# A change to a kernel

A Trainium2 kernel in raw Bass. Each change is traced through the code before it is run; then its result is given, and at the end why.

## The inputs

From the reference program:

~~~python
kernel_name = 'mk_perceiver_d2_seqx_r8_da69f1'
~~~

The reference program's inputs, by name, type and shape:

~~~text
x: float32 [2, 128, 128]
ctx_1024: float32 [2, 2048, 128]
mask_Bx1xSxS2_ff0: float32 [2, 1, 128, 2048]
L0_xattn_wq: float32 [128, 16, 8]
L0_xattn_wk: float32 [128, 16, 8]
L0_xattn_wv: float32 [128, 16, 8]
L0_xattn_wo: float32 [16, 8, 128]
L0_attn_W_dq: float32 [64, 128]
L0_attn_W_uq: float32 [128, 64]
L0_attn_W_dkv: float32 [64, 128]
L0_attn_W_uk: float32 [128, 64]
L0_attn_W_uv: float32 [128, 64]
L0_attn_W_o: float32 [128, 128]
L0_ffn_W: float32 [8, 128, 128]
L0_ffn_b: float32 [8, 128]
L0_ffn_logits: float32 [8]
L0_ffn_u: float32 [8]
L1_xattn_Wq: float32 [128, 128]
L1_xattn_Wk: float32 [128, 128]
L1_xattn_Wv: float32 [128, 128]
L1_xattn_Wo: float32 [128, 128]
L1_xattn_bo: float32 [128]
L1_attn_attn_w: float32 [384, 128]
L1_attn_attn_b: float32 [384]
L1_attn_out_w: float32 [128, 128]
L1_attn_out_b: float32 [128]
L1_ffn_router_weight: float32 [16, 128]
L1_ffn_e_bias: float32 [16]
L1_ffn_gate_w: float32 [16, 64, 128]
L1_ffn_up_w: float32 [16, 64, 128]
L1_ffn_down_w: float32 [16, 128, 64]
L1_ffn_sh_gate_w: float32 [128, 128]
L1_ffn_sh_up_w: float32 [128, 128]
L1_ffn_sh_down_w: float32 [128, 128]
~~~

## The kernel

This version passes the check below. Parts that the changes do not touch are left out, as marked.

~~~python
from contextlib import ExitStack
import numpy as np
import concourse.bass as bass
from concourse import mybir
F32 = mybir.dt.float32
BF16 = mybir.dt.bfloat16
U16 = mybir.dt.uint16
U32 = mybir.dt.uint32
I32 = mybir.dt.int32
ALU = mybir.AluOpType
ACT = mybir.ActivationFunctionType
AX = mybir.AxisListType
P = 128
B = 2
H = 16
HD = P // H
SK = 2048
NP = H // 2
NN = NP * B
KB = SK // P
PARTS = 3
SLOTS = [(0, 0), (0, 1), (0, 2), (1, 0), (1, 1), (2, 0)]
K_TIMES = [sum(kp == part for kp, _ in SLOTS) for part in range(PARTS)]
HR = len(SLOTS) * HD
HOFF = 64
VW = 17
VP = 32
U = 4
E = 16
FB = E * 64 // P
FB1 = FB + 1
GROUPS = 4
SCALE = float(HD) ** -0.5
BIG = 3.0e38
BIGHALF = 2.0e38
EPS = 1e-5
ROUTED_SCALE = 2.5
# ... lines 38 to 56 stand in the diff
        sems = {}
        def S(name):
            if name not in sems:
                sems[name] = ctx.enter_context(nc.semaphore(name))
            return sems[name]
        bank = ctx.enter_context(nc.psum_tensor("bank", [P, 8, 512], F32))
        kscr = nc.dram_tensor("k_scratch", (2, B, PARTS, H, HD, SK), BF16, kind="Internal").ap()
        wA = sb("wA", [P, PK_A_W])
        wB = sb("wB", [P, PK_B_W])
        wC = sb("wC", [64, PK_C_W])
# ... lines 67 to 70 left out
        selq = sb("selq", [P, PARTS * NP * P], BF16)
        rep = sb("rep", [E, FB * P])
        ident_b = sb("ident_b", [P, P], BF16)
        two_ident = sb("two_ident", [P, 2, P])
        kparts = sb("kparts", [P, PARTS, B * SK], BF16)
        k_rest = [sb(f"k_rest{i}", [P, 512]) for i in range(2)]
        v_all = [sb(f"v_all{l}", [P, NP, B, KB, VW]) for l in range(2)]
        kpair = [sb(f"kpair{i}", [P, SK], BF16) for i in range(U)]
# ... lines 79 to 99 left out
        rstd = sb("rstd", [P, B])
        xn = sb("xn", [P, B, P])
# ... lines 102 to 112 stand in the diff
        attT = sb("attT", [P, B * P])
        w_g = sb("w_g", [P, P])
# ... lines 115 to 137 left out
        r_mr2 = sb("r_mr2", [P, B, E])
        r_sum = sb("r_sum", [P, B])
# ... lines 140 to 146 stand in the diff
            return wA[:, PK_A[k]:PK_A[k] + w]
        def B_(k, w=P):
            return wB[:, PK_B[k]:PK_B[k] + w]
        def C_(k):
            return wC[:, PK_C[k]:PK_C[k] + P]
        def R_(k, w=P):
            return wR[0:1, PK_R[k]:PK_R[k] + w]
        ident = A_("ident")
        ones_row = R_("ones")
        sel_o = B_("sel_o", 18).rearrange("p (a c) -> p a c", a=2)
        WK = [A_("wk0"), B_("wk1")]
        WV = [A_("wv0"), B_("wv1")]
        WQ = [A_("wq0"), B_("wq1")]
        WO = [A_("wo0"), B_("wo1")]
# ... lines 161 to 167 stand in the diff
        @block.sync
        def _(sp):
            sp.dma_start(wA[:, :], packA).then_inc(S("in_A"), 16)
# ... lines 171 to 178 stand in the diff
                    for kp in range(PARTS):
                        sp.dma_start(kscr[l, b, kp, :, :, :],
                                     kparts[:, kp, b * SK:(b + 1) * SK]).then_inc(S(f"k_stored{b}"), 16)
            def load_k(l, p, b, u):
                for a in range(2):
                    row = a * HOFF
                    for kp in range(PARTS):
                        times = K_TIMES[kp]
                        src = kscr[l, b, kp, bass.ds(p * 2 + a, 1), :, :].rearrange("h d t -> (h d) t")
                        src = src.unsqueeze(0).to_broadcast([times, HD, SK])
                        sp.dma_start(kpair[u][row:row + times * HD, :], src).then_inc(S(f"k_loaded{u}"), 16)
                        row += times * HD
            def cross_k(l):
                for b in range(B):
                    sp.wait_ge(S(f"k_stored{b}"), 16 * PARTS * (l + 1))
                for n in range(3):
                    if l:
                        sp.wait_ge(S("b_done"), 8 * (NN * l + n - 3))
                    load_k(l, n // B, n % B, n)
                with sp.Fori(0, 3) as i:
                    for u in range(U):
                        sp.wait_ge(S("b_done"), i * 32 + (8 * (NN * l + u) + 1))
# ... lines 201 to 208 stand in the diff
            store_k(1)
            sp.wait_ge(S("idx"), 1)
            idx = sp.value_load(gidx[0:1, 0:1], min_val=0, max_val=7)
            sp.dma_start(wsel[:, :], ffnW[bass.ds(idx, 1), :, :]).then_inc(S("in_sel"), 16)
            sp.dma_start(bsel[:, :], ffnb[bass.ds(idx, 1), :]).then_inc(S("in_sel"), 16)
            cross_k(1)
            sp.wait_ge(S("y_ready"), 2)
            sp.dma_start(out.rearrange("b t d -> t b d"), x).then_inc(S("out_done"), 16)
            sp.wait_ge(S("out_done"), 16)
        @block.gpsimd
        def _(pool):
# ... lines 220 to 225 stand in the diff
            def prep_k(l, c):
                pool.wait_ge(S("k_mid"), 8 * l + c + 1)
                cols = slice(c * 512, (c + 1) * 512)
                pool.tensor_tensor(kparts[:, 2, cols], k_rest[c % 2][:, :], kparts[:, 1, cols], ALU.subtract) \
                    .then_inc(S("k_low"), 1)
            def cross_v(l):
# ... lines 232 to 234 left out
                def one(n, pp, u):
                    pool.wait_ge(S("pv_done"), n * 4 + (C_PV + 4 * NN * l - 4))
                    pool.tensor_copy(vpair[u % 2][:, :, 0:VW], pp).then_inc(S("v_pair"), 1)
                vl = v_all[l][:, :, :, :, :].rearrange("p a b k w -> p (a b k w)")
                with pool.Fori(0, 4) as i:
                    for u in range(U):
                        W = KB * VW
# ... lines 242 to 267 stand in the diff
            cross_v(1)
            norm("n4")
            causal(1)
            norm("n5")
            for f in range(FB):
                pool.wait_ge(S("f_inner"), f + 1)
                pool.wait_ge(S("f_weight"), f // 2 + 1)
                pool.tensor_tensor(f_h[:, f, :], f_h[:, f, :], f_c[:, f, :], ALU.mult).then_inc(S("f_scaled"), 1)
# ... lines 276 to 288 stand in the diff
                ins.then_inc(S("act_link"), 1)
                act.wait_ge(S("act_link"), chain[0])
            def copy(dst, src, scale=1.0):
                return act.activation(dst, src, ACT.Copy, scale=scale)
            def prep_k(l, c):
                k = 8 * l + c
                act.wait_ge(S("k_proj"), k + 1)
                if l and c % 4 == 0:
                    act.wait_ge(S(f"k_stored{c // 4}"), 16 * PARTS)
                copy(kparts[:, 0, c * 512:(c + 1) * 512], bank[:, k_bank(l, c), :]).then_inc(S("k_high"), 1)
            def prep_v(l, c):
                act.wait_ge(S("v_proj"), 8 * l + c + 1)
                b, kb = c // 4, (c % 4) * 4
                copy(v_all[l][:, :, b, kb:kb + 4, 0:16].rearrange("p a k w -> p k a w"),
                     bank[:, v_bank(l, c), :].rearrange("p (k a w) -> p k a w", k=4, a=NP)).then_inc(S("v_copied"), 1)
            def norm(ph):
                act.wait_ge(S(f"{ph}_xnTp"), 1)
                copy(xnT[:, :], bank[:, 0, 0:256]).then_inc(S(f"{ph}_xnT"), 1)
            def query(l):
                act.wait_ge(S("q_proj"), l + 1)
                copy(q_f[:, :], bank[:, 1, 0:256], SCALE).then_inc(S("q_f"), 1)
                act.wait_ge(S("q_f"), l + 1)
                copy(q_parts[:, 0, :], q_f[:, :]).then_inc(S("q_high"), 1)
            def cross(l):
                g0 = NN * l
                def put_q(dst):
                    copy(dst[0:64, 0:P], bank[0:64, 6, 0:P])
                    return copy(dst[64:P, P:2 * P], bank[64:P, 6, 0:P])
# ... lines 317 to 321 left out
                    put_q(q_exp[u % 2]).then_inc(S("qe_put"), 1)
# ... lines 323 to 329 stand in the diff
                        if j % 2 == 0:
                            act.wait_ge(S("pv_done"), n * 4 + (C_PV + 4 * g0 + j // 2 - 1))
                        act.activation(probs[:, j % 4, :], bank[:, 4 + j % 2, :], ACT.Exp) \
                            .then_inc(S("exp_done"), 1)
                        if j == 1 and qm:
# ... lines 335 to 340 stand in the diff
                    if n == 2:
# ... lines 342 to 344 left out
                with act.Fori(0, 3) as i:
                    for u in range(U):
# ... lines 347 to 363 stand in the diff
                def p_copy(w):
                    act.wait_ge(S("p_trans"), 8 * l + w + 1)
                    copy(pT[:, w, :], bank[:, w % 2, :]).then_inc(S("p_copied1"), 1)
# ... lines 367 to 385 stand in the diff
            act.wait_ge(S("gum_shift"), 1)
# ... lines 387 to 403 stand in the diff
                prep_v(1, c)
            norm("n2")
            for c in range(3, 6):
                prep_v(1, c)
            norm("n3")
# ... lines 409 to 412 left out
            norm("n4")
# ... lines 414 to 425 left out
            copy(combT[:, :], bank[0:E, 2, 0:256]).then_inc(S("combT"), 1)
# ... lines 427 to 433 left out
        def _(dve):
            chain = [0]
            def link(ins):
                chain[0] += 1
                ins.then_inc(S("dve_link"), 1)
                dve.wait_ge(S("dve_link"), chain[0])
            V = nc.vector
            for i in range(2):
# ... lines 442 to 444 left out
                V.memset(v_all[i][:, :, :, :, VW - 1:VW], 1.0).then_inc(S("v_zero"), 1)
# ... lines 446 to 452 stand in the diff
            V.memset(r_top4[:, :, :], BIG).then_inc(S("pv_done"), C_PV)
            dve.wait_ge(S("pv_done"), C_PV)
            def norm(ph, between=()):
                for b in range(B):
                    last = V.bn_stats(st[:, b, :], x[:, b, :])
                link(last)
                for b in range(B):
                    last = V.bn_aggr(mv[:, b, :], st[:, b, :])
                link(last)
                V.tensor_scalar(ve[:, :], mv[:, :, 1], EPS, None, ALU.add).then_inc(S(f"{ph}_var"), 1)
                for c in between:
                    prep_k(1, c)
                dve.wait_ge(S(f"{ph}_y0"), 1)
                link(V.tensor_tensor(yt[:, :], y0[:, :], y0[:, :], ALU.mult))
                link(V.tensor_tensor(yt[:, :], yt[:, :], ve[:, :], ALU.mult))
                link(V.tensor_scalar(yt[:, :], yt[:, :], -0.5, 1.5, ALU.mult, ALU.add))
                link(V.tensor_tensor(rstd[:, :], yt[:, :], y0[:, :], ALU.mult))
                for b in range(B):
                    V.tensor_scalar(xn[:, b, :], x[:, b, :], mv[:, b, 0:1], rstd[:, b:b + 1],
                                    ALU.subtract, ALU.mult).then_inc(S(f"{ph}_xn"), 1)
            def prep_k(l, c):
                k = 8 * l + c
                cols = slice(c * 512, (c + 1) * 512)
                dve.wait_ge(S("k_high"), k + 1)
                if k >= 2:
                    dve.wait_ge(S("k_low"), k - 1)
                V.tensor_tensor(k_rest[c % 2][:, :], bank[:, k_bank(l, c), :], kparts[:, 0, cols], ALU.subtract) \
                    .then_inc(S("k_rest1"), 1)
                dve.wait_ge(S("k_rest1"), k + 1)
                V.tensor_copy(kparts[:, 1, cols], k_rest[c % 2][:, :]).then_inc(S("k_mid"), 1)
# ... lines 483 to 488 left out
            def cross(l):
                g0 = NN * l
                def maxima(n, u, w):
                    dve.wait_ge(S("a_done"), n * 4 + (4 * g0 + w + 1))
                    V.tensor_reduce(mx[u % 2][:, w // 2, w % 2:w % 2 + 1],
                                    bank[:, 2 * (w % 2):2 * (w % 2) + 2, :], AX.XY, ALU.max) \
                        .then_inc(S("max_done"), 1)
                def rows(n, u):
                    m3 = m_rows[u % 2][:, :].rearrange("q (a r) -> q a r", a=2)
                    dve.wait_ge(S("max_done"), n * 4 + (4 * g0 + 4))
# ... lines 499 to 501 left out
                    V.tensor_copy(m3[:, :, HR], negm[:, :]).then_inc(S("m_high"), 1)
                    dve.wait_ge(S("m_high"), n + (g0 + 1))
                    V.tensor_tensor(m3[:, :, HR + 1], negm[:, :], m3[:, :, HR], ALU.subtract) \
                        .then_inc(S("m_rows"), 1)
                def divide(n, u, off, b):
                    ps = bank[:, 6, 256:256 + 18].rearrange("p (a c) -> p a c", a=2)
                    dve.wait_ge(S("o_heads"), n + (17 * l + 1))
                    V.reciprocal(o_rec[:, :], ps[:, :, HD]).then_inc(S("o_rec"), 1)
                    dve.wait_ge(S("o_rec"), n + (17 * l + 1))
# ... lines 511 to 520 stand in the diff
                            divide(n, u, i * 32 + 16 * ((u + 1) // 2), (u + 1) % 2)
                for n in range(2):
                    for w in range(4):
                        maxima(n, n, w)
                    if n == 0:
                        rows(0, 0)
                with dve.Fori(0, 3) as i:
                    for u in range(U):
# ... lines 529 to 557 stand in the diff
                        .then_inc(S("s_max"), 1)
                def s_sub(w):
                    dve.wait_ge(S("s_max"), 8 * l + w + 1)
                    v = s_sb[:, w, :].rearrange("p (h k) -> p h k", h=4)
                    V.tensor_tensor(v, v, s_mx[:, w, :].unsqueeze(2).to_broadcast([P, 4, P]), ALU.subtract) \
                        .then_inc(S("s_sub"), 1)
                def p_copy(w):
                    dve.wait_ge(S("p_trans"), 8 * l + w + 1)
                    V.tensor_copy(pT[:, w, :], bank[:, w % 2, :]).then_inc(S("p_copied0"), 1)
                for w in range(8 + 4):
# ... lines 568 to 585 stand in the diff
                    dve.wait_ge(S("att_out"), 1)
                    link(V.tensor_tensor(x[:, :, :], bank[:, 4, 0:256].rearrange("p (b d) -> p b d", b=B), x[:, :, :],
                                         ALU.add))
            dve.wait_ge(S("in_R"), 16)
            link(V.tensor_reduce(gum[:, 34:35], R_("logits", 8), AX.X, ALU.max))
# ... lines 591 to 593 left out
            V.tensor_reduce(gum[:, 32:33], gum[:, 24:32], AX.X, ALU.add).then_inc(S("gum_sum"), 1)
            dve.wait_ge(S("gum_lse"), 1)
            link(V.tensor_scalar(gum[:, 36:44], gum[:, 16:24], gum[:, 33:34], None, ALU.subtract))
            dve.wait_ge(S("gum_ln"), 1)
            link(V.tensor_tensor(gum[:, 44:52], gum[:, 36:44], gum[:, 8:16], ALU.subtract))
            link(V.max(gum[:, 52:60], gum[:, 44:52]))
# ... lines 600 to 609 stand in the diff
            V.tensor_copy(w_gT[:, :], bank[:, 2, P:2 * P])
# ... lines 611 to 618 left out
            V.tensor_scalar(v_scratch(s_sb), mflat, 0.0, None, ALU.not_equal, ALU.add, accum_out=flag_f[:, 0:1]) \
                .then_inc(S("flag_rows"), 1)
# ... lines 621 to 627 stand in the diff
            link(V.tensor_tensor(x[:, :, :], bank[:, 1, 0:256].rearrange("p (b d) -> p b d", b=B), x[:, :, :], ALU.add))
            norm("n3")
            query(1)
            cross(1)
            norm("n4")
            self_attention(1)
            norm("n5")
            dve.wait_ge(S("r_exp"), 1)
            link(V.tensor_scalar(r_e[:, :, :], r_e[:, :, :], 1.0, None, ALU.add))
            link(V.reciprocal(r_sc[:, :, :], r_e[:, :, :]))
# ... lines 638 to 669 left out
            V.tensor_tensor(comb[:, :, :], r_mr2[:, :, :], r_sum[:, :].unsqueeze(2).to_broadcast([P, B, E]),
                            ALU.mult).then_inc(S("comb"), 1)
            for f in range(FB1 + 1):
                if f < FB1:
# ... lines 674 to 676 left out
                    V.scalar_tensor_tensor(f_a[:, f % 2, :], f_t[:, f, :], 1.0, bank[:, 3 + f % 4, 0:256],
                                           ALU.add, ALU.mult).then_inc(S("f_silu"), 1)
# ... lines 679 to 683 left out
            for b in range(B):
                dve.wait_ge(S("down_done"), 1)
                V.tensor_tensor(x[:, b, :], bank[:, b, 0:P], x[:, b, :], ALU.add).then_inc(S("y_ready"), 1)
        @block.tensor
        def _(pe):
            T = nc.tensor
            def mm(out_, lhsT, rhs, start=True, stop=True, **kw):
                return T.matmul(out_, lhsT=lhsT, rhs=rhs, start=start, stop=stop, **kw)
            def prep_k(l, c):
# ... lines 693 to 700 stand in the diff
                if l or c >= 2:
                    pe.wait_ge(S("v_copied"), k if l else k - 1)
                for i in range(4):
                    last = mm(bank[:, v_bank(l, c), i * P:(i + 1) * P],
                              ctxT_s[:, c * 512 + i * P:c * 512 + (i + 1) * P], WV[l])
                last.then_inc(S("v_proj"), 1)
            def norm(ph):
                for b in range(B):
                    pe.wait_ge(S(f"{ph}_xn"), b + 1)
                    last = T.transpose(bank[:, 0, b * P:(b + 1) * P], xn[:, b, :], ident)
                last.then_inc(S(f"{ph}_xnTp"), 1)
                pe.wait_ge(S(f"{ph}_xnT"), 1)
            def query(l):
                mm(bank[:, 1, 0:256], WQ[l], xnT[:, :]).then_inc(S("q_proj"), 1)
            def cross(l, masked):
# ... lines 716 to 729 left out
                def a_unit(n, u, w):
                    if w == 0:
                        pe.wait_ge(S("qm_put"), n + (g0 + 1))
                        pe.wait_ge(S(f"k_loaded{u % U}"), (n - u % U) * 24 + 96 * (g0 // U + 1))
                    if not (isinstance(n, int) and 4 * (n + g0) + w - 1 <= 0):
                        pe.wait_ge(S("max_done"), n * 4 + (4 * g0 + w - 1))
# ... lines 736 to 755 left out
                def pv_group(n, u, k):
                    if k == 0:
                        pe.wait_ge(S("v_pair"), n + (g0 + 1))
# ... lines 759 to 766 left out
                def heads(n, u):
                    pe.wait_ge(S("o_taken"), n + (17 * l + 1))
                    pe.wait_ge(S("o_div"), n + (17 * l + C_DIV))
                    for a in range(2):
                        last = mm(bank[:, 6, 256 + 9 * a:256 + 9 * (a + 1)], o_sb[(u + 1) % 2][:, a * P:(a + 1) * P],
                                  sel_o[:, a, :])
# ... lines 773 to 782 stand in the diff
                            pe.wait_ge(S("o_div"), n + (17 * l + C_DIV))
                            put_max(n + 3, p_of(i, u + 3), (u + 3) % 2)
                        if k:
                            pv_group(n, u, k - 1)
                        if k == 1 and qe:
                            pe.wait_ge(S("qm_put"), (n + (g0 + 4)) if qm else g0 + NN)
                            pe.wait_ge(S("o_div"), n + (17 * l + C_DIV))
                            put_exp(n + 1, p_of(i, u + 1), u + 1)
                        if k == 2:
                            pe.wait_ge(S("qe_put"), (n + (g0 + 2)) if qe else g0 + NN)
                            heads(n, u)
                    pv_group(n, u, 3)
# ... lines 795 to 803 left out
                with pe.Fori(0, 3) as i:
                    for u in range(U):
# ... lines 806 to 819 stand in the diff
                    if l:
                        last = mm(bank[:, 1 + b, 0:P], ones_row, R_("bo1"), start=False)
# ... lines 822 to 829 stand in the diff
                        last = mm(bank[:, 3, b * P:(b + 1) * P], ones_row, R_("bv"), start=False)
                last.then_inc(S("v_self"), 1)
# ... lines 832 to 842 stand in the diff
                        pe.wait_ge(S(f"p_copied{w % 2}"), 4 * l + w // 2)
                    for h in range(4):
                        last = T.transpose(bank[:, w % 2, h * P:(h + 1) * P], s_sb[:, w, h * P:(h + 1) * P], ident)
                    last.then_inc(S("p_trans"), 1)
# ... lines 847 to 872 stand in the diff
                    pe.wait_ge(S("attT"), 1)
                    for b in range(B):
                        mm(bank[:, 4, b * P:(b + 1) * P], attT[:, b * P:(b + 1) * P], B_("aoT"), stop=False)
# ... lines 876 to 888 stand in the diff
            pe.wait_ge(S("in_B"), 16)
            pe.wait_ge(S("in_C"), 16)
            mm(bank[:, 2, 0:P], C_("w_dq"), C_("w_uqT"))
            mm(bank[:, 2, P:2 * P], C_("w_uqT"), C_("w_dq"))
            mm(bank[0:64, 2, 2 * P:3 * P], B_("w_uv", 64), B_("w_oT")).then_inc(S("fold1"), 1)
            pe.wait_ge(S("fold1_c"), 1)
            mm(bank[:, 3, 0:P], C_("w_dkv"), v_eff[:, :])
            mm(bank[0:64, 3, P:2 * P], B_("w_uk", 64), w_gT[:, :]).then_inc(S("fold2"), 1)
            pe.wait_ge(S("fold2_c"), 1)
            mm(bank[:, 2, 0:P], C_("w_dkv"), k_effT[:, :]).then_inc(S("fold3"), 1)
            pe.wait_ge(S("fold3_c"), 1)
            pe.wait_ge(S("flag_rows"), 1)
            mm(bank[0:1, 3, 0:1], flag_f[:, 0:1], ones_col[:, :]).then_inc(S("flag_sum"), 1)
            pe.wait_ge(S("flag"), 1)
            pe.wait_ge(S("q_split"), 1)
# ... lines 904 to 917 stand in the diff
                prep_v(1, c)
            norm("n2")
            pe.wait_ge(S("in_sel"), 32)
            for b in range(B):
                mm(bank[:, 1, b * P:(b + 1) * P], xnT[:, b * P:(b + 1) * P], wsel[:, :], stop=False)
                last = mm(bank[:, 1, b * P:(b + 1) * P], ones_row, bsel[:, :], start=False)
# ... lines 924 to 939 left out
            mm(bank[:, 1, 64:64 + E], ones_row, R_("ebias", E)).then_inc(S("r_logits"), 1)
# ... lines 941 to 956 left out
            def down(f, first, final):
                pe.wait_ge(S("f_scaled"), f + 1) if f < FB else pe.wait_ge(S("f_inner"), FB1)
# ... lines 959 to 981 left out
def constants():
    one = np.uint16(0x3F80)
    selq = np.zeros((P, PARTS, NP, P), np.uint16)
    for h in range(H):
# ... lines 986 to 1011 stand in the diff
                            f["L0_xattn_wv"].reshape(P, P), f["L0_xattn_wo"].reshape(P, P), ident], axis=1)
    aw = f["L1_attn_attn_w"].reshape(H, 3, HD, P)
    ab = f["L1_attn_attn_b"].reshape(H, 3, HD)
    aq, ak, av = (aw[:, i].reshape(P, P).T for i in range(3))
# ... lines 1016 to 1022 stand in the diff
                            f["L1_ffn_e_bias"], np.ones(P, np.float32)])[None, :]
    down = np.concatenate([f["L1_ffn_down_w"].transpose(0, 2, 1).reshape(E * 64, P), f["L1_ffn_sh_down_w"].T], axis=0)
    packM = np.concatenate([f["L1_ffn_gate_w"].reshape(E * 64, P).T, f["L1_ffn_sh_gate_w"].T,
                            f["L1_ffn_up_w"].reshape(E * 64, P).T, f["L1_ffn_sh_up_w"].T,
# ... lines 1027 to 1033 stand in the diff
        a = np.ascontiguousarray(a)
        arrays["in_" + name] = a
        args.append(nc.dram_tensor("in_" + name, a.shape, mybir.dt.from_np(a.dtype), kind="ExternalInput").ap())
    out = nc.dram_tensor("out_0", (B, P, P), F32, kind="ExternalOutput").ap()
    perceiver_kernel(nc, *args, out)
    r = run_bass_kernel_spmd(nc, [arrays], core_ids=[0])
    return r.results[0]["out_0"]
~~~

## The check

Each version is built for the chip and then run in the instruction-level simulator with its race detector on. The run must end, and the outputs must be finite and agree with the reference within bounds. A version can fail by a data race, a semaphore race, a deadlock, NaN or inf, wrong values, a read of memory that it has not written, or a refusal by the build. The simulator fills memory that was never written with NaN and refuses most reads of bytes that still belong to an earlier tile.

## Change 1, to the kernel above

~~~diff
--- before.py
+++ after.py
@@ -38,19 +38,20 @@
 PK_A = dict(x=0, wq0=256, wk0=384, wv0=512, wo0=640, ident=768)
 PK_A_W = 896
 PK_B = dict(wk1=0, wv1=128, wq1=256, wo1=384, w_oT=512, w_uv=640, w_uk=704, aq=768, ak=896, av=1024,
-            aoT=1152, router=1280, hmask=1296, sel_o=1312, bq=1330, bk=1331)
-PK_B_W = 1332
+            aoT=1152, router=1280, hsel=1296, sel_o=1300, bq=1318, bk=1319)
+PK_B_W = 1320
 PK_C = dict(w_dq=0, w_uqT=128, w_dkv=256)
 PK_C_W = 384
 PK_R = dict(u=0, logits=8, bo1=16, bv=144, bout=272, ebias=400, ones=416)
 PK_R_W = 544
 PK_M = dict(gate=0, up=1152, down=2304)
 PK_M_W = 3456
-SA_PREP = {0: 3, 1: 4, 3: 5, 4: 6, 6: 7}
+K1_BANK = (0, 1, 2, 3, 4, 5, 4, 3)
+K1_UNIT = 2
 C_EXP = 4
 C_PV = 16
 C_DIV = 1
-def perceiver_kernel(nc, packA, packB, packC, packR, packM, ffnW, ffnb, mask, ctxT, selq_d, krows_d, rep_d, out):
+def perceiver_kernel(nc, packA, packB, packC, packR, packM, ffnW, ffnb, mask, ctxT, selq_d, rep_d, out):
     with ExitStack() as ctx:
         def sb(name, shape, dt=F32):
             return ctx.enter_context(nc.sbuf_tensor(name, shape, dt))
@@ -102,11 +103,12 @@
         xnT = sb("xnT", [P, B * P])
         qT = sb("qT", [P, B * P])
         kT = sb("kT", [P, B * P])
-        kflat = v_all[0][:, :, :, :, :].rearrange("p a b k w -> p (a b k w)")[:, 0:B * H * P]
-        kexp = kflat.rearrange("p (b h k) -> p b h k", b=B, h=H)
+        dead_v = v_all[0][:, :, :, :, :].rearrange("p a b k w -> p (a b k w)")
+        kexp = dead_v[:, 0:B * 4 * P].rearrange("p (b j k) -> p b j k", b=B, j=4)
+        v32 = dead_v[:, B * 4 * P:B * 4 * P + B * H * VP].rearrange("p (b h w) -> p b h w", b=B, h=H)
         s_sb = sb("s_sb", [P, 2 * 4, 512])
         pT = mask_s[:, :, :].rearrange("p b (w n) -> p (b w) n", n=512)
-        v9 = sb("v9", [P, B, H, HD + 1])
+        o_flat = sb("o_flat", [P, B, 512])
         s_mx = sb("s_mx", [P, 8, 4])
         s_rec = sb("s_rec", [P, B, H])
         att = sb("att", [P, B, P])
@@ -140,7 +142,7 @@
         comb = sb("comb", [P, B, E])
         combT = sb("combT", [E, B * P])
         f_t = s_sb[:, :, :].rearrange("p w n -> p (w n)")[:, 0:FB1 * 256].rearrange("p (f t) -> p f t", t=256)
-        f_h = kflat[:, 0:FB1 * 256].rearrange("p (f t) -> p f t", t=256)
+        f_h = dead_v[:, 0:FB1 * 256].rearrange("p (f t) -> p f t", t=256)
         f_a = kpair[0][:, :].bitcast(F32)[:, 0:512].rearrange("p (i t) -> p i t", i=2)
         f_c = pT[:, 0:4, :].rearrange("p w (i t) -> p (w i) t", t=256)
         def A_(k, w=P):
@@ -161,7 +163,7 @@
         def r_bank(k):
             return 2 if k % 2 else 7
         def k_bank(l, c):
-            return 6 if l else 6 + c % 2
+            return K1_BANK[c] if l else 6 + c % 2
         def v_bank(l, c):
             return 7 if l else 4 + c % 2
         block = ctx.enter_context(nc.Block())
@@ -171,8 +173,11 @@
             for c in range(4):
                 sp.dma_start(ctxT_s[:, c * 1024:(c + 1) * 1024], ctxT[:, c * 1024:(c + 1) * 1024]) \
                     .then_inc(S(f"in_ctx{c}"), 16)
+            sp.dma_start(selq[:, :].bitcast(U16), selq_d).then_inc(S("in_selq"), 16)
             for b in range(B):
                 sp.dma_start(mask_s[:, b, :], mask[b, 0, :, :]).then_inc(S("in_mask"), 16)
+            sp.dma_start(wB[:, :], packB).then_inc(S("in_B"), 16)
+            sp.dma_start(wC[:, :], packC).then_inc(S("in_C"), 16)
             def store_k(l):
                 for b in range(B):
                     sp.wait_ge(S("k_low"), 8 * l + 4 * b + 4)
@@ -201,8 +206,8 @@
                         load_k(l, i * 2 + (u + 3) // 2, (u + 3) % B, (u + 3) % U)
                 sp.wait_ge(S("b_done"), 8 * (NN * l + 12))
                 load_k(l, NP - 1, 1, 3)
-            sp.wait_ge(S("krows_in"), 16 * 2 * U)
             store_k(0)
+            sp.wait_ge(S("k_ones"), U)
             cross_k(0)
             sp.dma_start(wM[:, :], packM).then_inc(S("in_M"), 16)
             sp.dma_start(rep[:, :], rep_d).then_inc(S("in_M"), 16)
@@ -220,6 +225,13 @@
             pool.memset(mhalf[:, :], -0.5).then_inc(S("mhalf"), 1)
             for i in range(2):
                 pool.memset(vpair[i][:, :, :], 0.0).then_inc(S("v_zero"), 1)
+            for i in range(U):
+                pool.memset(kpair[i][:, :], 1.0).then_inc(S("k_ones"), 1)
+            pool.wait_ge(S("in_A"), 16)
+            pool.tensor_copy(ident_b[:, :], ident)
+            for a in range(2):
+                last = pool.tensor_copy(two_ident[:, a, :], ident)
+            last.then_inc(S("idents"), 1)
             def norm(ph):
                 pool.wait_ge(S(f"{ph}_var"), 1)
                 pool.tensor_tensor(y0[:, :], ve[:, :], mhalf[:, :], ALU.pow).then_inc(S(f"{ph}_y0"), 1)
@@ -242,26 +254,29 @@
                         src = vl[:, bass.ds(i * (U * W) + u * W, W)].rearrange("p (k w) -> p k w", w=VW)
                         one(i * U + u, src, u)
             def causal(l):
-                pool.wait_ge(S("kT"), l + 1)
-                pool.tensor_tensor(kexp[:, 1, :, :], kT[:, P:2 * P].unsqueeze(1).to_broadcast([P, H, P]),
-                                   B_("hmask", H).unsqueeze(2).to_broadcast([P, H, P]), ALU.mult) \
-                    .then_inc(S("kexp1"), 1)
                 for w in range(8):
                     pool.wait_ge(S("s_copied"), 8 * l + w + 1)
                     v = s_sb[:, w, :].rearrange("p (h k) -> p h k", h=4)
                     pool.affine_select(out=v, in_=v, compare_op=ALU.is_ge, fill=(-BIG if l == 0 else -10000.0),
                                        base=0, pattern=[[0, 4], [-1, P]], channel_multiplier=1) \
                         .then_inc(S("s_masked"), 1)
-                    if l == 0 and w in SA_PREP:
-                        prep_k(1, SA_PREP[w])
+                    if l == 0 and w == K1_UNIT:
+                        prep_k(1, 7)
             pool.wait_ge(S("mhalf"), 1)
             norm("n0")
             for c in range(8):
                 prep_k(0, c)
             cross_v(0)
+            for c in range(4):
+                prep_k(1, c)
+            pool.wait_ge(S("v_pair"), NN)
+            pool.memset(v32, 0.0).then_inc(S("v32_zero"), 1)
+            pool.wait_ge(S("v32_zero"), 1)
+            pool.memset(v32[:, :, :, HD:HD + 1], 1.0).then_inc(S("v32_ones"), 1)
+            for c in range(4, 6):
+                prep_k(1, c)
             norm("n1")
-            for c in range(3):
-                prep_k(1, c)
+            prep_k(1, 6)
             causal(0)
             norm("n2")
             norm("n3")
@@ -276,13 +291,6 @@
         @block.scalar
         def _(act):
             act.dma_start(wR[:, :], packR).then_inc(S("in_R"), 16)
-            act.dma_start(selq[:, :].bitcast(U16), selq_d).then_inc(S("in_selq"), 16)
-            act.dma_start(wB[:, :], packB).then_inc(S("in_B"), 16)
-            act.dma_start(wC[:, :], packC).then_inc(S("in_C"), 16)
-            for i in range(U):
-                for a in range(2):
-                    act.dma_start(kpair[i][a * HOFF + HR:(a + 1) * HOFF, :].bitcast(U16), krows_d) \
-                        .then_inc(S("krows_in"), 16)
             chain = [0]
             def link(ins):
                 chain[0] += 1
@@ -323,7 +331,7 @@
                 def take_o(n, u):
                     act.wait_ge(S("pv_done"), n * 4 + (C_PV + 4 * g0))
                     copy(o_sb[(u + 1) % 2][:, :], bank[:, 7, 0:256]).then_inc(S("o_taken"), 1)
-                def body(n, u, qm, qe):
+                def body(n, u, qm, qe, n_tail=None):
                     take_o(n, u)
                     for j in range(8):
                         act.wait_ge(S("b_done"), n * 8 + (8 * g0 + j + 1))
@@ -335,6 +343,8 @@
                             put_qm(n + 3, u + 3)
                         if j == 3 and qe:
                             put_qe(n + 1, u + 1)
+                        if l == 0 and n_tail is not None and j in (2, 6):
+                            prep_k(1, 2 * n_tail + j // 4)
                 act.wait_ge(S("q_zero"), 4)
                 act.wait_ge(S("o_zero"), 1)
                 for n in range(3):
@@ -347,17 +357,21 @@
                         body(i * U + u, u, True, True)
                 for u in range(U):
                     n = 12 + u
-                    body(n, u, n + 3 < NN, n + 1 < NN)
+                    body(n, u, n + 3 < NN, n + 1 < NN, n - 14 if n >= 14 else None)
                 take_o(NN, 0)
                 act.wait_ge(S("oT_p"), l + 1)
                 copy(oT[:, :], bank[:, 0, 0:256]).then_inc(S("oT"), 1)
+                if l == 0:
+                    for c in range(4, 7):
+                        prep_k(1, c)
             def self_attention(l):
                 act.wait_ge(S("v_self"), l + 1)
-                copy(v9[:, :, :, 0:HD], bank[:, 3, 0:256].rearrange("p (b h d) -> p b h d", b=B, d=HD)) \
-                    .then_inc(S("v9"), 1)
+                act.wait_ge(S("v32_ones"), 1)
+                copy(v32[:, :, :, 0:HD], bank[:, 3, 0:256].rearrange("p (b h d) -> p b h d", b=B, d=HD)) \
+                    .then_inc(S("v32"), 1)
                 def s_copy(w):
                     act.wait_ge(S("s_done"), 8 * l + w + 1)
-                    copy(s_sb[:, w, :], bank[:, 4 + w % 2, :]).then_inc(S("s_copied"), 1)
+                    copy(s_sb[:, w, :], bank[:, 4 + w % 4, :]).then_inc(S("s_copied"), 1)
                 def s_exp(w):
                     act.wait_ge(S("s_sub"), 8 * l + w + 1)
                     act.activation(s_sb[:, w, :], s_sb[:, w, :], ACT.Exp).then_inc(S("s_exp"), 1)
@@ -367,19 +381,19 @@
                 for w in range(8 + 6):
                     if w < 8:
                         s_copy(w)
-                    if l == 0 and w in SA_PREP:
-                        prep_k(1, SA_PREP[w])
+                    if l == 0 and w == K1_UNIT:
+                        prep_k(1, 7)
                     if 3 <= w < 11:
                         s_exp(w - 3)
                     if w >= 6 and w % 2 == 0:
                         p_copy(w - 5)
+                    if w in (10, 13):
+                        b = w // 13
+                        act.wait_ge(S("pv_self"), 8 * l + 4 * b + 4)
+                        copy(o_flat[:, b, :], bank[:, 2 + 2 * b, :]).then_inc(S("o_flat"), 1)
                 if l:
                     act.wait_ge(S("attT_p"), 1)
                     copy(attT[:, :], bank[:, 3, 0:256]).then_inc(S("attT"), 1)
-            act.wait_ge(S("in_A"), 16)
-            copy(ident_b[:, :], ident)
-            copy(two_ident[:, 0, :], ident)
-            copy(two_ident[:, 1, :], ident).then_inc(S("idents"), 1)
             act.wait_ge(S("in_R"), 16)
             link(act.activation(gum[:, 0:8], R_("u", 8), ACT.Ln))
             act.activation(gum[:, 8:16], gum[:, 0:8], ACT.Ln, scale=-1.0).then_inc(S("gum_ln"), 1)
@@ -387,17 +401,15 @@
             act.activation(gum[:, 24:32], gum[:, 16:24], ACT.Exp).then_inc(S("gum_exp"), 1)
             act.wait_ge(S("gum_sum"), 1)
             act.activation(gum[:, 33:34], gum[:, 32:33], ACT.Ln).then_inc(S("gum_lse"), 1)
+            for c in range(2):
+                prep_k(0, c)
             norm("n0")
-            for c in range(4):
-                prep_k(0, c)
             query(0)
-            for c in range(4, 8):
+            for c in range(2, 8):
                 prep_k(0, c)
             for c in range(8):
                 prep_v(0, c)
             cross(0)
-            for c in range(3):
-                prep_k(1, c)
             norm("n1")
             self_attention(0)
             for c in range(3):
@@ -446,7 +458,6 @@
             V.memset(o_sb[0][:, :], 1.0)
             V.memset(bank[:, 7, 0:256], 1.0).then_inc(S("o_zero"), 1)
             V.memset(onorm[:, :, :], 0.0).then_inc(S("o_div"), C_DIV)
-            V.memset(v9[:, :, :, HD:HD + 1], 1.0).then_inc(S("v9_ones"), 1)
             V.memset(ones_col[:, :], 1.0).then_inc(S("exp_done"), C_EXP)
             V.memset(r_gs[:, :, :], -BIG)
             V.memset(r_top[:, :, :], BIG)
@@ -511,10 +522,12 @@
                     dst = onorm[:, b, bass.ds(off, 16)].rearrange("p (a d) -> p a d", a=2)
                     V.tensor_tensor(dst, ps[:, :, 0:HD], o_rec[:, :].unsqueeze(2).to_broadcast([P, 2, HD]), ALU.mult) \
                         .then_inc(S("o_div"), 1)
-                def body(n, u, i, ahead, more):
+                def body(n, u, i, ahead, more, n_tail=None):
                     if more:
                         rows(n + 1, u + 1)
                     for w in range(4):
+                        if l == 0 and n_tail is not None and w % 2:
+                            prep_k(1, 2 * n_tail + w // 2)
                         if ahead:
                             maxima(n + 2, u, w)
                         if w == 2:
@@ -529,29 +542,27 @@
                         body(i * U + u, u, i, True, True)
                 for u in range(U):
                     n = 12 + u
-                    body(n, u, 3, n + 2 < NN, n + 1 < NN)
+                    body(n, u, 3, n + 2 < NN, n + 1 < NN, n - 14 if n >= 14 else None)
                 divide(NN, 0, 32 * 4, 1)
+                if l == 0:
+                    for c in range(4, 6):
+                        prep_k(1, c)
                 for b in range(B):
                     dve.wait_ge(S("o_out"), 2 * l + b + 1)
                     last = V.tensor_tensor(x[:, b, :], bank[:, 1 + b, 0:P], x[:, b, :], ALU.add)
                 link(last)
             def self_attention(l):
-                dve.wait_ge(S("q_self"), l + 1)
-                if l:
-                    V.tensor_scalar(qT[:, :], bank[:, 1, 0:256], B_("bq", 1), SCALE, ALU.add, ALU.mult) \
-                        .then_inc(S("qT"), 1)
+                bk, bq = (B_("bk", 1), B_("bq", 1)) if l else (0.0, 0.0)
+                for b in range(B):
                     dve.wait_ge(S("k_self"), l + 1)
-                    V.tensor_scalar(kT[:, :], bank[:, 2, 0:256], B_("bk", 1), None, ALU.add).then_inc(S("kT"), 1)
-                else:
-                    V.tensor_scalar(qT[:, :], bank[:, 1, 0:256], SCALE, None, ALU.mult).then_inc(S("qT"), 1)
-                    dve.wait_ge(S("k_self"), l + 1)
-                    V.tensor_copy(kT[:, :], bank[:, 2, 0:256]).then_inc(S("kT"), 1)
-                dve.wait_ge(S("kT"), l + 1)
-                for g in range(4):
-                    V.tensor_tensor(kexp[:, 0, 4 * g:4 * g + 4, :],
-                                    kT[:, 0:P].unsqueeze(1).to_broadcast([P, 4, P]),
-                                    B_("hmask", H)[:, 4 * g:4 * g + 4].unsqueeze(2).to_broadcast([P, 4, P]), ALU.mult) \
-                        .then_inc(S("kexp0"), 1)
+                    V.scalar_tensor_tensor(kexp[:, b, :, :],
+                                           bank[:, 2, b * P:(b + 1) * P].unsqueeze(1).to_broadcast([P, 4, P]), bk,
+                                           B_("hsel", 4).unsqueeze(2).to_broadcast([P, 4, P]), ALU.add, ALU.mult) \
+                        .then_inc(S("kexp"), 1)
+                    if b == 0:
+                        dve.wait_ge(S("q_self"), l + 1)
+                        V.tensor_scalar(qT[:, :], bank[:, 1, 0:256], bq, SCALE, ALU.add, ALU.mult) \
+                            .then_inc(S("qT"), 1)
                 def s_max(w):
                     dve.wait_ge(S("s_masked"), 8 * l + w + 1)
                     V.tensor_reduce(s_mx[:, w, :], s_sb[:, w, :].rearrange("p (h k) -> p h k", h=4), AX.X, ALU.max) \
@@ -568,18 +579,18 @@
                     if w < 8:
                         s_max(w)
                         s_sub(w)
-                    if l == 0 and w in SA_PREP:
-                        prep_k(1, SA_PREP[w])
+                    if l == 0 and w == K1_UNIT:
+                        prep_k(1, 7)
                     if w >= 4 and w % 2 == 0:
                         p_copy(w - 4)
-                dve.wait_ge(S("pv_self"), 8 * l + 8)
-                o9 = bank[:, 2, 0:B * H * 9].rearrange("p (b h c) -> p b h c", b=B, c=HD + 1)
-                link(V.reciprocal(s_rec[:, :, :], o9[:, :, :, HD]))
-                for b in range(B):
-                    last = V.tensor_tensor(att[:, b, :].rearrange("p (h d) -> p h d", h=H), o9[:, b, :, 0:HD],
-                                           s_rec[:, b, :].unsqueeze(2).to_broadcast([P, H, HD]), ALU.mult)
-                last.then_inc(S("att"), 1)
-                dve.wait_ge(S("att"), l + 1)
+                for b in range(B):
+                    dve.wait_ge(S("o_back"), 2 * l + b + 1)
+                    o = bank[:, 5 + b, :].rearrange("p (h w) -> p h w", w=VP)
+                    link(V.reciprocal(s_rec[:, b, :], o[:, :, HD]))
+                    V.tensor_tensor(att[:, b, :].rearrange("p (h d) -> p h d", h=H), o[:, :, 0:HD],
+                                    s_rec[:, b, :].unsqueeze(2).to_broadcast([P, H, HD]), ALU.mult) \
+                        .then_inc(S("att"), 1)
+                dve.wait_ge(S("att"), 2 * l + 2)
                 if l == 0:
                     link(V.tensor_tensor(x[:, :, :], att[:, :, :], x[:, :, :], ALU.add))
                 else:
@@ -600,10 +611,10 @@
             V.max_index(gidx[:, :], gum[:, 52:60], gum[:, 44:52]).then_inc(S("idx"), 1)
             dve.wait_ge(S("in_A"), 16)
             norm("n0")
-            for c in range(4):
+            for c in range(2):
                 prep_k(0, c)
             query(0)
-            for c in range(4, 8):
+            for c in range(2, 8):
                 prep_k(0, c)
             dve.wait_ge(S("fold1"), 1)
             V.tensor_copy(w_g[:, :], bank[:, 2, 0:P])
@@ -621,7 +632,7 @@
             dve.wait_ge(S("flag_sum"), 1)
             V.tensor_copy(flag_i[:, :], bank[0:1, 3, 0:1]).then_inc(S("flag"), 1)
             cross(0)
-            norm("n1", range(3))
+            norm("n1", (6,))
             self_attention(0)
             norm("n2")
             dve.wait_ge(S("ff_out"), 1)
@@ -693,8 +704,8 @@
                 k = 8 * l + c
                 if l == 0:
                     pe.wait_ge(S(f"in_ctx{c // 2}"), 16)
-                if l or c >= 2:
-                    pe.wait_ge(S("k_rest1"), k if l else k - 1)
+                if c >= 2:
+                    pe.wait_ge(S("k_rest1"), k - 1)
                 mm(bank[:, k_bank(l, c), :], WK[l], ctxT_s[:, c * 512:(c + 1) * 512]).then_inc(S("k_proj"), 1)
             def prep_v(l, c):
                 k = 8 * l + c
@@ -773,10 +784,14 @@
                     last.then_inc(S("o_heads"), 1)
                 def p_of(i, k):
                     return i * (2 * P) + (k // 2) * P
-                def body(n, u, i, ahead, qm, qe):
+                def body(n, u, i, ahead, qm, qe, n_tail=None):
                     for k in range(4):
                         b_unit(n, u, 2 * k)
                         b_unit(n, u, 2 * k + 1)
+                        if l == 0 and n_tail is not None and k % 2 == 0:
+                            if n_tail == k == 0:
+                                pe.wait_ge(S("max_done"), 4 * NN)
+                            prep_k(1, 2 * n_tail + k // 2)
                         if ahead:
                             a_unit(n + 2, u + 2, k)
                         if k == 0 and qm:
@@ -806,14 +821,19 @@
                         body(i * U + u, u, i, True, True, True)
                 for u in range(U):
                     n = 12 + u
-                    body(n, u, 3, n + 2 < NN, n + 3 < NN, n + 1 < NN)
+                    body(n, u, 3, n + 2 < NN, n + 3 < NN, n + 1 < NN, n - 14 if n >= 14 else None)
                 heads(NN, 0)
             def cross_out(l):
                 pe.wait_ge(S("o_div"), 17 * (l + 1) + C_DIV)
                 pe.wait_ge(S("max_done"), 4 * NN * (l + 1))
+                if l == 0:
+                    pe.wait_ge(S("k_rest1"), 8 + 3)
                 for b in range(B):
                     last = T.transpose(bank[:, 0, b * P:(b + 1) * P], onorm[:, b, 16:16 + P], ident)
                 last.then_inc(S("oT_p"), 1)
+                if l == 0:
+                    for c in range(4, 6):
+                        prep_k(1, c)
                 pe.wait_ge(S("oT"), l + 1)
                 for b in range(B):
                     last = mm(bank[:, 1 + b, 0:P], oT[:, b * P:(b + 1) * P], WO[l], stop=(l == 0))
@@ -822,8 +842,10 @@
                     last.then_inc(S("o_out"), 1)
             def self_attention(l):
                 wq, wk, wv = (B_("aq"), B_("ak"), B_("av")) if l else (w_g[:, :], wk_eff[:, :], wv_eff[:, :])
+                mm(bank[:, 2, 0:256], wk, xnT[:, :]).then_inc(S("k_self"), 1)
                 mm(bank[:, 1, 0:256], wq, xnT[:, :]).then_inc(S("q_self"), 1)
-                mm(bank[:, 2, 0:256], wk, xnT[:, :]).then_inc(S("k_self"), 1)
+                if l == 0:
+                    pe.wait_ge(S("k_rest1"), 8 + 7)
                 for b in range(B):
                     last = mm(bank[:, 3, b * P:(b + 1) * P], xnT[:, b * P:(b + 1) * P], wv, stop=(l == 0))
                     if l:
@@ -832,11 +854,12 @@
                 pe.wait_ge(S("qT"), l + 1)
                 def scores(w):
                     b, g = w // 4, w % 4
-                    pe.wait_ge(S("kexp1"), l + 1) if b else pe.wait_ge(S("kexp0"), 4 * l + g + 1)
-                    if w >= 2:
-                        pe.wait_ge(S("s_copied"), 8 * l + w - 1)
-                    mm(bank[:, 4 + w % 2, :], qT[:, b * P:(b + 1) * P],
-                       kexp[:, b, 4 * g:4 * g + 4, :].rearrange("p h k -> p (h k)")).then_inc(S("s_done"), 1)
+                    rows = slice(g * 32, (g + 1) * 32)
+                    pe.wait_ge(S("kexp"), 2 * l + b + 1)
+                    if w >= 4:
+                        pe.wait_ge(S("s_copied"), 8 * l + w - 3)
+                    mm(bank[:, 4 + g, :], qT[rows, b * P:(b + 1) * P],
+                       kexp[rows, b, :, :].rearrange("p j k -> p (j k)")).then_inc(S("s_done"), 1)
                 def transposes(w):
                     pe.wait_ge(S("s_exp"), 8 * l + w + 1)
                     if w >= 2:
@@ -847,26 +870,33 @@
                 def values(w):
                     b, g = w // 4, w % 4
                     pe.wait_ge(S(f"p_copied{w % 2}"), 4 * l + w // 2 + 1)
-                    for h in range(4):
-                        hh = 4 * g + h
-                        c = (b * H + hh) * (HD + 1)
-                        last = mm(bank[:, 2, c:c + HD + 1], pT[:, w, h * P:(h + 1) * P], v9[:, b, hh, :])
+                    for t in range(4):
+                        last = mm(bank[t * 32:(t + 1) * 32, 2 + 2 * b, g * P:(g + 1) * P], v32[:, b, 4 * g + t, :],
+                                  pT[:, w, t * P:(t + 1) * P])
                     last.then_inc(S("pv_self"), 1)
+                def back(b):
+                    pe.wait_ge(S("o_flat"), 2 * l + b + 1)
+                    for g in range(4):
+                        last = T.transpose(bank[:, 5 + b, g * P:(g + 1) * P], o_flat[:, b, g * P:(g + 1) * P], ident)
+                    last.then_inc(S("o_back"), 1)
                 for w in range(8 + 4):
-                    if w < 8:
-                        scores(w)
-                        if l == 0 and w in SA_PREP:
-                            prep_k(1, SA_PREP[w])
+                    if w < 2:
+                        for g in range(4):
+                            scores(4 * w + g)
+                    if l == 0 and w == 0:
+                        pe.wait_ge(S("v32"), 1)
+                        prep_k(1, 7)
                     if w >= 4:
                         if w == 4:
-                            pe.wait_ge(S("kT"), l + 1)
-                            pe.wait_ge(S("v9"), l + 1)
+                            pe.wait_ge(S("v32"), l + 1)
                         transposes(w - 4)
                         if w >= 5:
                             values(w - 5)
                 values(7)
+                back(0)
+                back(1)
                 if l:
-                    pe.wait_ge(S("att"), 2)
+                    pe.wait_ge(S("att"), 4)
                     for b in range(B):
                         last = T.transpose(bank[:, 3, b * P:(b + 1) * P], att[:, b, :], ident)
                     last.then_inc(S("attT_p"), 1)
@@ -876,13 +906,12 @@
                         last = mm(bank[:, 4, b * P:(b + 1) * P], ones_row, R_("bout"), start=False)
                     last.then_inc(S("att_out"), 1)
             pe.wait_ge(S("in_A"), 16)
-            pe.wait_ge(S("idents"), 1)
             pe.wait_ge(S("o_zero"), 1)
+            for c in range(2):
+                prep_k(0, c)
             norm("n0")
-            for c in range(4):
-                prep_k(0, c)
             query(0)
-            for c in range(4, 8):
+            for c in range(2, 8):
                 prep_k(0, c)
             for c in range(8):
                 prep_v(0, c)
@@ -904,14 +933,14 @@
             pe.wait_ge(S("in_selq"), 16)
             pe.wait_ge(S("m_zero"), 2)
             pe.wait_ge(S("v_copied"), 8)
+            pe.wait_ge(S("idents"), 1)
             entries = pe.value_load(flag_i[0:1, 0:1], min_val=0, max_val=P * B * SK)
             with pe.If(entries > 0):
                 cross(0, True)
             with pe.Else():
                 cross(0, False)
             cross_out(0)
-            for c in range(3):
-                prep_k(1, c)
+            prep_k(1, 6)
             norm("n1")
             self_attention(0)
             for c in range(3):
@@ -986,26 +1015,24 @@
         for s, (_, qp) in enumerate(SLOTS):
             for d in range(HD):
                 selq[h * HD + d, qp, h // 2, (h % 2) * HOFF + s * HD + d] = one
-    krows = np.zeros((HOFF - HR, SK), np.uint16)
-    krows[0:2] = one
     sel_o = np.zeros((P, 2, 9), np.float32)
     for t in range(4):
         for a in range(2):
             for d in range(HD):
                 sel_o[t * 32 + a * HD + d, a, d] = 1.0
             sel_o[t * 32 + 2 * HD, a, HD] = 1.0
-    hmask = np.zeros((P, H), np.float32)
+    hsel = np.zeros((P, 4), np.float32)
     for h in range(H):
-        hmask[h * HD:(h + 1) * HD, h] = 1.0
+        hsel[h * HD:(h + 1) * HD, h % 4] = 1.0
     rep = np.zeros((E, FB * P), np.float32)
     for e in range(E):
         rep[e, e * 64:(e + 1) * 64] = 1.0
-    return selq.reshape(P, PARTS * NP * P), krows, sel_o.reshape(P, 18), hmask, rep
+    return selq.reshape(P, PARTS * NP * P), sel_o.reshape(P, 18), hsel, rep
 def kernel(**inp):
     import concourse.bacc as bacc
     from concourse.bass_utils import run_bass_kernel_spmd
     f = {k: np.ascontiguousarray(v) for k, v in inp.items()}
-    selq, krows, sel_o, hmask, rep = constants()
+    selq, sel_o, hsel, rep = constants()
     x = f["x"]
     ident = np.eye(P, dtype=np.float32)
     packA = np.concatenate([x[0], x[1], f["L0_xattn_wq"].reshape(P, P), f["L0_xattn_wk"].reshape(P, P),
@@ -1016,7 +1043,7 @@
     bq, bk, bv = (ab[:, i].reshape(P) for i in range(3))
     packB = np.concatenate([f["L1_xattn_Wk"].T, f["L1_xattn_Wv"].T, f["L1_xattn_Wq"].T, f["L1_xattn_Wo"].T,
                             f["L0_attn_W_o"].T, f["L0_attn_W_uv"], f["L0_attn_W_uk"], aq, ak, av,
-                            f["L1_attn_out_w"].T, f["L1_ffn_router_weight"].T, hmask, sel_o,
+                            f["L1_attn_out_w"].T, f["L1_ffn_router_weight"].T, hsel, sel_o,
                             bq[:, None], bk[:, None]], axis=1)
     packC = np.concatenate([f["L0_attn_W_dq"], f["L0_attn_W_uq"].T, f["L0_attn_W_dkv"]], axis=1)
     packR = np.concatenate([f["L0_ffn_u"], f["L0_ffn_logits"], f["L1_xattn_bo"], bv, f["L1_attn_out_b"],
@@ -1027,7 +1054,7 @@
                             down.reshape(FB1, P, P).transpose(1, 0, 2).reshape(P, FB1 * P)], axis=1)
     ctxT = f["ctx_1024"].reshape(B * SK, P).T
     ins = dict(packA=packA, packB=packB, packC=packC, packR=packR, packM=packM, ffnW=f["L0_ffn_W"], ffnb=f["L0_ffn_b"],
-               mask=f["mask_Bx1xSxS2_ff0"], ctxT=ctxT, selq_d=selq, krows_d=krows, rep_d=rep)
+               mask=f["mask_Bx1xSxS2_ff0"], ctxT=ctxT, selq_d=selq, rep_d=rep)
     nc = bacc.Bacc("TRN2", target_bir_lowering=False, num_devices=1)
     arrays, args = {}, []
     for name, a in ins.items():
~~~

### Trace

1. Hunks in order.
- Constants: `hmask`(16) becomes `hsel`(4), PK_B_W is 1320, and `K1_BANK`, `K1_UNIT` are new.
- Aliases: `kexp` takes floats 0:1024 and `v32` floats 1024:2048 of `v_all[0]`. `o_flat` replaces `v9`.
- `k_bank`: layer 1 uses banks 0,1,2,3,4,5,4,3.
- SP: takes the selq, packB and packC loads, and waits `k_ones`.
- Pool: `kpair` memset, identity copies, `v32` fill, new prep order.
- ACT: DMAs removed, tail `prep_k`, `v32`, `s_copy` from bank 4 + w%4, `o_flat`.
- DVE: tail `prep_k`, masked `kexp` per batch, `o_back` division.
- PE: k_rest1 waits changed, tail prep, 32-row scores, values into quadrants of banks 2 and 4, `back` into banks 5 and 6.
- Host: packs and arguments follow.

2. Packs. sel_o spans 1300 to 1318, bq is at 1318, bk at 1319, width 1320. The packB concatenation order is hsel, sel_o, bq, bk, and `krows_d` is gone from the signature, `ins` and `constants()` alike. Consistent.

3. `kpair`. Rows 48..63 and 112..127 were one, one, then zeros; now all are one. Does the product change? `selq` only fills columns `(h%2)*64 + s*8 + d` up to 47, so the max pass has zero q there. In the exp pass rows 48 and 49 carry `m3[:, :, HR]` and `HR + 1`. Columns 50..63 of `m_rows` must be zero; their initialisation (probably behind `m_zero`) is left out. Under the old zeros they only had to be finite, so this remains an unseen dependence. Memset against loads: four increments on `k_ones`, and SP waits for U = 4 before `cross_k(0)`.

4. Start-up. PE runs prep 0 and 1 (banks 6, 7) after `o_zero`, then norm. ACT copies both before `norm("n0")`; DVE does n0 first, then prep. PE's norm needs xn from DVE, which needs Pool's y0; Pool needs only in_A and var. PE chunk 2 waits k_rest1 >= 1, which DVE produces before `query`. No cycle. `idents` is now waited just before `cross(0)`; norm transposes use `ident` from wA, covered by in_A.

5. Tail of cross(0), n = 14. May bank 0 be overwritten by chunk 0? `a_unit` runs ahead only while n+2 < 16, and PE waits max_done >= 64, supplied by DVE's body 13. Then bank 0 gets chunk 0 after b-units 0 and 1; ACT copies it after j=2; DVE takes it at w=1 (k_high 9, k_low >= 7). Chunk 1 goes to bank 1 at k=2, ACT j=6, DVE w=3. ACT's j=3 `put_qe` follows its prep, which needs PE work already issued, so PE's qe_put wait at k=2 is met.

6. n = 15. PE chunk 2 needs k_rest1 >= 9, chunk 3 needs 10: both from DVE's body 14. DVE chunk 2 needs k_low >= 9, thus Pool past `cross_v(0)`. Pool's last copy waits pv_done 15*4 + 12 = 72, meaning units 0..13 finished: available. Pool then does chunks 0..3, v32, 4, 5. That cycle question is settled by the 72.

7. cross_out. k_rest1 >= 11 frees banks 0, 1, 2 before the transposes into 0 and the o_out writes into 1 and 2. Chunk 4 goes to bank 4: PE already waited o_div 18, downstream of every exp read of banks 4 and 5. Chunk 5 waits 12. ACT copies oT before chunks 4..6, so PE's `oT` wait is met. Chunk 6 reuses bank 4 with k_rest1 >= 13, which is chunk 4 consumed. DVE takes 6 in n1 between var and y0, with k_low >= 13 given by Pool's chunk 4 before `norm("n1")`. The kparts overwrite is guarded in ACT by k_stored0 and k_stored1 >= 48 at c = 0 and 4; DVE and Pool follow ACT.

8. `v32`. 2048 of 4352 floats of v_all[0] are used. Pool waits v_pair >= 16, so its own reads are over. Zero, wait, ones, then ACT waits v32_ones before writing columns 0:8. DVE writes kexp after k_low waits that follow cross_v. f_h (2304 floats) overlaps both but is used only after layer 1 attention, so the ones survive to l=1.

9. Attention banks, l=0. PE waits k_rest1 >= 15 before v_self in bank 3 and scores(0) in bank 4, so chunks 3 and 6 are consumed. After `v32` >= 1, bank 3 holds chunk 7. ACT, DVE and Pool process it at w=2: Pool has issued select 2 first, DVE has s_max(2), ACT has s_copy(2). PE scores(7) waits s_copied 4, which ACT reaches at w=3. No cycle. k_low >= 14 at DVE is Pool's chunk 5.

10. Row tiling. K=32 operands both start at 32g, and outputs go to bank 4+g. The Trainium skill's tensor engine page allows row tiles at 0/32/64/96, and its PSUM page forbids different row tiles in one bank together; here each g owns a bank. Head algebra: rows 32g hold heads 4g..4g+3, and `hsel[:, h % 4]` picks head 4g+j. Right. `scalar_tensor_tensor` has one PSUM tensor and SBUF for the rest, within the VectorE limit.

11. values. lhsT [128,32], rhs [128,128], output [32,128] at quadrant t, columns g*128. Each is a complete group, so clearing bits harms nothing (PSUM page: bits, not data). Bank 2 at values(0): DVE's p_copy(0) follows both kexp reads. Bank 4 at values(4): follows s_exp(4), hence s_copied of w=4. All 128 rows by 512 columns are written, padding coming from zero v32 columns. ACT at w=10 waits pv_self 4, PE's values(3) at its w=8; at w=13 it waits 8, after its own p_copy(7) at w=12.

12. back. o_flat rows are t*32+w and columns g*128+q, so the transpose gives head 4g+t at `(h w)`, matching DVE. Banks 5 and 6 had scores 5 and 6 copied long before. DVE waits o_back 2l+b+1; att counts 2 per layer, and PE waits 4 at l=1. For l=1, v32 >= 2 is waited, bank 4 is reused for att_out after o_flat(1) and att, and bank 3 after v32.

13. Space: o_flat adds 4096 B and v9 frees 1152 B, with wB 48 B less. Growth is about 3 KB; the total cannot be formed from the printed lines.

14. Weighing: no fault found. Riskiest access is bank 4, passing through exps, chunks 4 and 6, scores and values; `pe.wait_ge(S("k_rest1"), 8 + 7)` closes the reuse by scores(0). Remaining doubts are the unseen m_rows zeroing and the total space. A pass is expected.

Verdict before the run: it passes the check (chance of passing: 82 in 100).

### Result

The version passed the check.

## Why change 1 passed

A near version deadlocked:

~~~text
DeadlockException: Deadlock detected!
simulate(): machine quiescent with 22 timeline(s) still parked — deadlock:
  core 0 I-1221: parked on SemWait { wait: SyncWait { sync_type: semaphore, id: 156, ant_name: Some("k_proj"), wait_mode: sem_ge_imm, wait_value: Some(16), wait_reg: None }, receive_overhead_ns: 8 }
  core 0 I-2160: parked on SemWait { wait: SyncWait { sync_type: semaphore, id: 157, ant_name: Some("k_high"), wait_mode: sem_ge_imm, wait_value: Some(16), wait_reg: None }, receive_overhead_ns: 11 }
[cut]
~~~

From that version to this one:

~~~diff
--- before.py
+++ after.py
@@ -884,5 +884,5 @@
                         for g in range(4):
                             scores(4 * w + g)
-                    if l == 0 and w == K1_UNIT:
+                    if l == 0 and w == 0:
                         pe.wait_ge(S("v32"), 1)
                         prep_k(1, 7)
~~~

The tightest place is where PE issues chunk 7 among the layer 0 scores. PE issues scores 0 to 3 at w=0 and 4 to 7 at w=1. scores(7) waits `pe.wait_ge(S("s_copied"), 8 * l + w - 3)`, which is 4. ACT makes the fourth copy at its w=3, but first, at w=2 (`K1_UNIT`), it runs `prep_k(1, 7)`, which waits k_proj 8*1 + 7 + 1 = 16. PE must therefore issue chunk 7 before scores(7). `if l == 0 and w == 0:` does so: it comes after scores 0 to 3, which need no s_copied wait, and behind `S("v32")`, which ACT increments before its first s_copy.

The near version used `w == K1_UNIT`, so chunk 7 stood behind scores(7). PE would stop at s_copied 3 while ACT stopped before s_copy(3). The message shows the waits on `k_proj` 16 and `k_high` 16: ACT's wait and DVE's chunk 7 wait behind it. PE's own parked wait is not in the printed part and follows from the code. The rule comes from the code: each engine's stream meets its waits in program order, and these two waits formed a cycle.

On a chip. No chip run of this version is shown, and a pass in the simulator leaves that open.

The trace in hindsight. The forecast was right. Step 9 decided it: it sets "scores(7) waits s_copied 4, which ACT reaches at w=3" beside chunk 7 at ACT's w=2. Its numbers hold, but it never states that PE issues chunk 7 before scores(7), and quotes no line for it. Step 14 ranks the reuse of bank 4 as riskiest instead of this order.



Recounted: 72 in step 6, 11 and 13 in step 7, 15 and 14 in step 9, and 4096 B and 1152 B in step 13 all agree with the code. Steps 3 and 13 left doubts on unprinted lines, the zeroing of `m_rows` and the space total. The result settles both for the simulator and the build.

To carry over. When score tiles are issued in larger groups and a projection is slotted among them, list each engine's waits in program order. Check that the projection is issued before the first score whose copy count lies beyond the consumer's own wait for that projection.
